# Deeper ring of block masks between ScalarE and VectorE in the edge-sorting phase, built partly from counting-phase scratch rows

A Trainium2 kernel in raw Bass, reviewed for correctness before it was run.

## The reference

~~~python
import numpy as np
import jax
import jax.numpy as jnp
def _softmax(x, axis=-1):
    return jax.nn.softmax(x, axis=axis)
def _gelu(x):
    return jax.nn.gelu(x, approximate=True)
def _silu(x):
    return jax.nn.silu(x)
def _sigmoid(x):
    return jax.nn.sigmoid(x)
def _layernorm(x, axis=-1, eps=1e-05):
    m = jnp.mean(x, axis=axis, keepdims=True)
    v = jnp.var(x, axis=axis, keepdims=True)
    return (x - m) / jnp.sqrt(v + eps)
def _scatter_add(tgt, idx, src, axis=0):
    return tgt.at[idx].add(src)
def _segment_sum(src, seg, n):
    return jax.ops.segment_sum(src, seg, n)
kernel_name = 'mk_gps_d1_gnn_r8_d74edc'
def setup_inputs(seed: int=0):
    np.random.seed(seed)
    _w = jnp.asarray
    def _rec_inputs():
        import jax
        import jax.numpy as jnp
        _gk = jax.random.key(seed)
        x = -0.0003713 + 1 * jax.random.normal(jax.random.fold_in(_gk, 1), (6250, 256), jnp.float32)
        src = jax.random.randint(jax.random.fold_in(_gk, 2), (100000,), 0, 6250, jnp.int32)
        dst = jax.random.randint(jax.random.fold_in(_gk, 3), (100000,), 0, 6250, jnp.int32)
        _o = jnp.argsort(dst, stable=True)
        src = src[_o]
        dst = dst[_o]
        return (x, src, dst)
    x, src, dst = _rec_inputs()
    def _L0_gnn_setup():
        import jax, jax.numpy as jnp
        import numpy as np
        N = 6250
        E = 200000
        F_IN = 256
        F_OUT = 256
        ALPHA = 0.2
        key = jax.random.key(seed)
        ks = jax.random.split(key, 7)
        x = jax.random.normal(ks[0], (N, F_IN), dtype=jnp.float32)
        row = jax.random.randint(ks[1], (E,), 0, N, dtype=jnp.int32)
        col = jax.random.randint(ks[2], (E,), 0, N, dtype=jnp.int32)
        W_w = jax.random.normal(ks[3], (F_IN, F_OUT), dtype=jnp.float32) / np.sqrt(F_IN).astype(np.float32)
        W_b = jax.random.normal(ks[4], (F_OUT,), dtype=jnp.float32) * 0.01
        a_w = jax.random.normal(ks[5], (2 * F_OUT,), dtype=jnp.float32) / np.sqrt(2 * F_OUT).astype(np.float32)
        a_b = jax.random.normal(ks[6], (1,), dtype=jnp.float32) * 0.01
        return {'x': x, 'W_w': W_w, 'W_b': W_b, 'a_w': a_w, 'a_b': a_b, 'row': row, 'col': col}
    _L0_gnn_all = _L0_gnn_setup()
    _L0_gnn_in = {k: v for k, v in _L0_gnn_all.items() if k in ('W_w', 'W_b', 'a_w', 'a_b')}
    del _L0_gnn_all
    def _L0_mix_setup():
        import jax, jax.numpy as jnp
        import numpy as np
        D_MODEL = 256
        NHEAD = 8
        D_HEAD = D_MODEL // NHEAD
        DIM_FF = 1024
        B, L = (4, 2048)
        LN_EPS = 1e-05
        def _layernorm(x, g, b):
            mu = jnp.mean(x, axis=-1, keepdims=True)
            var = jnp.mean((x - mu) ** 2, axis=-1, keepdims=True)
            return (x - mu) * jax.lax.rsqrt(var + LN_EPS) * g + b
        def _phi(x):
            return jnp.where(x > 0, x + 1.0, jnp.exp(x))
        key = jax.random.key(seed)
        ks = jax.random.split(key, 16)
        s_in = 1.0 / np.sqrt(D_MODEL)
        s_ff = 1.0 / np.sqrt(DIM_FF)
        inp = {'x': jax.random.normal(ks[0], (B, L, D_MODEL), dtype=jnp.float32), 'Wq': jax.random.normal(ks[1], (D_MODEL, D_MODEL), dtype=jnp.float32) * s_in, 'bq': jnp.zeros((D_MODEL,), jnp.float32), 'Wk': jax.random.normal(ks[2], (D_MODEL, D_MODEL), dtype=jnp.float32) * s_in, 'bk': jnp.zeros((D_MODEL,), jnp.float32), 'Wv': jax.random.normal(ks[3], (D_MODEL, D_MODEL), dtype=jnp.float32) * s_in, 'bv': jnp.zeros((D_MODEL,), jnp.float32), 'Wo': jax.random.normal(ks[4], (D_MODEL, D_MODEL), dtype=jnp.float32) * s_in, 'bo': jnp.zeros((D_MODEL,), jnp.float32), 'W1': jax.random.normal(ks[5], (D_MODEL, DIM_FF), dtype=jnp.float32) * s_in, 'b1': jnp.zeros((DIM_FF,), jnp.float32), 'W2': jax.random.normal(ks[6], (DIM_FF, D_MODEL), dtype=jnp.float32) * s_ff, 'b2': jnp.zeros((D_MODEL,), jnp.float32), 'ln1_g': jnp.ones((D_MODEL,), jnp.float32), 'ln1_b': jnp.zeros((D_MODEL,), jnp.float32), 'ln2_g': jnp.ones((D_MODEL,), jnp.float32), 'ln2_b': jnp.zeros((D_MODEL,), jnp.float32)}
        return inp
    _L0_mix_all = _L0_mix_setup()
    _L0_mix_in = {k: v for k, v in _L0_mix_all.items() if k in ('Wq', 'bq', 'Wk', 'bk', 'Wv', 'bv', 'Wo', 'bo', 'W1', 'b1', 'W2', 'b2', 'ln1_g', 'ln1_b', 'ln2_g', 'ln2_b')}
    del _L0_mix_all
    def _L0_ffn_setup():
        import jax, jax.numpy as jnp
        import numpy as np
        E, D, H, TOP_K = (6, 256, 256, 2)
        ROUTER_H = D // 2
        key = jax.random.key(seed)
        ks = jax.random.split(key, 12)
        s = 1.0 / np.sqrt(D)
        sh = 1.0 / np.sqrt(H)
        sr = 1.0 / np.sqrt(ROUTER_H)
        return {'features': jax.random.normal(ks[0], (8, 512, D), dtype=jnp.float32), 'router_w1': jax.random.uniform(ks[1], (D, ROUTER_H), jnp.float32, -s, s), 'router_b1': jnp.zeros((ROUTER_H,), jnp.float32), 'router_w2': jax.random.uniform(ks[2], (ROUTER_H, E), jnp.float32, -sr, sr), 'router_b2': jnp.zeros((E,), jnp.float32), 'expert_w1': jax.random.uniform(ks[3], (E, D, H), jnp.float32, -s, s), 'expert_b1': jnp.zeros((E, H), jnp.float32), 'expert_w2': jax.random.uniform(ks[4], (E, H, H), jnp.float32, -sh, sh), 'expert_b2': jnp.zeros((E, H), jnp.float32), 'expert_w3': jax.random.uniform(ks[5], (E, H, D), jnp.float32, -sh, sh), 'expert_b3': jnp.zeros((E, D), jnp.float32)}
    _L0_ffn_all = _L0_ffn_setup()
    _L0_ffn_in = {k: v for k, v in _L0_ffn_all.items() if k in ('router_w1', 'router_b1', 'router_w2', 'router_b2', 'expert_w1', 'expert_b1', 'expert_w2', 'expert_b2', 'expert_w3', 'expert_b3')}
    del _L0_ffn_all
    return {'x': x, 'src': src, 'dst': dst, 'L0_gnn_W_w': _L0_gnn_in['W_w'], 'L0_gnn_W_b': _L0_gnn_in['W_b'], 'L0_gnn_a_w': _L0_gnn_in['a_w'], 'L0_gnn_a_b': _L0_gnn_in['a_b'], 'L0_mix_Wq': _L0_mix_in['Wq'], 'L0_mix_bq': _L0_mix_in['bq'], 'L0_mix_Wk': _L0_mix_in['Wk'], 'L0_mix_bk': _L0_mix_in['bk'], 'L0_mix_Wv': _L0_mix_in['Wv'], 'L0_mix_bv': _L0_mix_in['bv'], 'L0_mix_Wo': _L0_mix_in['Wo'], 'L0_mix_bo': _L0_mix_in['bo'], 'L0_mix_W1': _L0_mix_in['W1'], 'L0_mix_b1': _L0_mix_in['b1'], 'L0_mix_W2': _L0_mix_in['W2'], 'L0_mix_b2': _L0_mix_in['b2'], 'L0_mix_ln1_g': _L0_mix_in['ln1_g'], 'L0_mix_ln1_b': _L0_mix_in['ln1_b'], 'L0_mix_ln2_g': _L0_mix_in['ln2_g'], 'L0_mix_ln2_b': _L0_mix_in['ln2_b'], 'L0_ffn_router_w1': _L0_ffn_in['router_w1'], 'L0_ffn_router_b1': _L0_ffn_in['router_b1'], 'L0_ffn_router_w2': _L0_ffn_in['router_w2'], 'L0_ffn_router_b2': _L0_ffn_in['router_b2'], 'L0_ffn_expert_w1': _L0_ffn_in['expert_w1'], 'L0_ffn_expert_b1': _L0_ffn_in['expert_b1'], 'L0_ffn_expert_w2': _L0_ffn_in['expert_w2'], 'L0_ffn_expert_b2': _L0_ffn_in['expert_b2'], 'L0_ffn_expert_w3': _L0_ffn_in['expert_w3'], 'L0_ffn_expert_b3': _L0_ffn_in['expert_b3']}
def reference(x, src, dst, L0_gnn_W_w, L0_gnn_W_b, L0_gnn_a_w, L0_gnn_a_b, L0_mix_Wq, L0_mix_bq, L0_mix_Wk, L0_mix_bk, L0_mix_Wv, L0_mix_bv, L0_mix_Wo, L0_mix_bo, L0_mix_W1, L0_mix_b1, L0_mix_W2, L0_mix_b2, L0_mix_ln1_g, L0_mix_ln1_b, L0_mix_ln2_g, L0_mix_ln2_b, L0_ffn_router_w1, L0_ffn_router_b1, L0_ffn_router_w2, L0_ffn_router_b2, L0_ffn_expert_w1, L0_ffn_expert_b1, L0_ffn_expert_w2, L0_ffn_expert_b2, L0_ffn_expert_w3, L0_ffn_expert_b3):
    import jax
    import jax.numpy as jnp
    def _L0_gnn_ref(x, W_w, W_b, a_w, a_b, row, col):
        import jax, jax.numpy as jnp
        import numpy as np
        N = 6250
        E = 200000
        F_IN = 256
        F_OUT = 256
        ALPHA = 0.2
        Wh = x @ W_w + W_b
        f_dst_part = Wh @ a_w[:F_OUT]
        f_row_part = Wh @ a_w[F_OUT:]
        e = f_dst_part[col] + f_row_part[row] + a_b[0]
        e = jnp.where(e > 0, e, ALPHA * e)
        m = jax.ops.segment_max(e, row, num_segments=N)
        ex = jnp.exp(e - m[row])
        denom = jax.ops.segment_sum(ex, row, num_segments=N)
        att = ex / denom[row]
        h_prime = jax.ops.segment_sum(att[:, None] * Wh[col], row, num_segments=N)
        return jax.nn.relu(h_prime)
    def _L0_mix_ref(x, Wq, bq, Wk, bk, Wv, bv, Wo, bo, W1, b1, W2, b2, ln1_g, ln1_b, ln2_g, ln2_b):
        import jax, jax.numpy as jnp
        import numpy as np
        D_MODEL = 256
        NHEAD = 8
        D_HEAD = D_MODEL // NHEAD
        DIM_FF = 1024
        B, L = (4, 2048)
        LN_EPS = 1e-05
        def _layernorm(x, g, b):
            mu = jnp.mean(x, axis=-1, keepdims=True)
            var = jnp.mean((x - mu) ** 2, axis=-1, keepdims=True)
            return (x - mu) * jax.lax.rsqrt(var + LN_EPS) * g + b
        def _phi(x):
            return jnp.where(x > 0, x + 1.0, jnp.exp(x))
        Bq, Lq, _ = x.shape
        q = (x @ Wq + bq).reshape(Bq, Lq, NHEAD, D_HEAD)
        k = (x @ Wk + bk).reshape(Bq, Lq, NHEAD, D_HEAD)
        v = (x @ Wv + bv).reshape(Bq, Lq, NHEAD, D_HEAD)
        q_phi = _phi(q)
        k_phi = _phi(k)
        kv = jnp.einsum('blhd,blhe->bhde', k_phi, v)
        k_sum = k_phi.sum(axis=1)
        z = 1.0 / (jnp.einsum('blhd,bhd->blh', q_phi, k_sum) + 1e-06)
        out = jnp.einsum('blhd,bhde,blh->blhe', q_phi, kv, z)
        out = out.reshape(Bq, Lq, D_MODEL) @ Wo + bo
        x = _layernorm(x + out, ln1_g, ln1_b)
        ff = jax.nn.relu(x @ W1 + b1) @ W2 + b2
        x = _layernorm(x + ff, ln2_g, ln2_b)
        return x
    def _L0_ffn_ref(features, router_w1, router_b1, router_w2, router_b2, expert_w1, expert_b1, expert_w2, expert_b2, expert_w3, expert_b3):
        import jax, jax.numpy as jnp
        import numpy as np
        E, D, H, TOP_K = (6, 256, 256, 2)
        ROUTER_H = D // 2
        rh = jax.nn.relu(features @ router_w1 + router_b1)
        expert_logits = jax.nn.softmax(rh @ router_w2 + router_b2, axis=-1)
        top_w, top_i = jax.lax.top_k(expert_logits, TOP_K)
        routing_weights = jax.nn.softmax(top_w, axis=-1)
        h1 = jax.nn.relu(jnp.einsum('bsd,edh->bseh', features, expert_w1) + expert_b1)
        h2 = jax.nn.relu(jnp.einsum('bseh,ehf->bsef', h1, expert_w2) + expert_b2)
        expert_out = jnp.einsum('bsef,efo->bseo', h2, expert_w3) + expert_b3
        sel = jnp.take_along_axis(expert_out, top_i[:, :, :, None], axis=2)
        combined = jnp.sum(sel * routing_weights[..., None], axis=2)
        return combined
    xn = _layernorm(x, axis=-1)
    x = x + _L0_gnn_ref(xn, L0_gnn_W_w, L0_gnn_W_b, L0_gnn_a_w, L0_gnn_a_b, src, dst) + _L0_mix_ref(xn[None], L0_mix_Wq, L0_mix_bq, L0_mix_Wk, L0_mix_bk, L0_mix_Wv, L0_mix_bv, L0_mix_Wo, L0_mix_bo, L0_mix_W1, L0_mix_b1, L0_mix_W2, L0_mix_b2, L0_mix_ln1_g, L0_mix_ln1_b, L0_mix_ln2_g, L0_mix_ln2_b)[0]
    x = x + _L0_ffn_ref(_layernorm(x, axis=-1)[None], L0_ffn_router_w1, L0_ffn_router_b1, L0_ffn_router_w2, L0_ffn_router_b2, L0_ffn_expert_w1, L0_ffn_expert_b1, L0_ffn_expert_w2, L0_ffn_expert_b2, L0_ffn_expert_w3, L0_ffn_expert_b3)[0]
    return x
_drawn_inputs = setup_inputs
def setup_inputs(seed=0):
    import zlib
    import numpy as np
    out = dict(_drawn_inputs(seed))
    spreads = {'L0_mix_bq': (0.0, 0.8),
     'L0_mix_bk': (0.0, 0.8),
     'L0_mix_bv': (0.0, 0.1),
     'L0_mix_bo': (0.0, 0.1),
     'L0_mix_b1': (0.0, 0.1),
     'L0_mix_b2': (0.0, 0.1),
     'L0_mix_ln1_g': (1.0, 0.2),
     'L0_mix_ln1_b': (0.0, 0.1),
     'L0_mix_ln2_g': (1.0, 0.2),
     'L0_mix_ln2_b': (0.0, 0.1),
     'L0_ffn_router_b1': (0.0, 0.393),
     'L0_ffn_router_b2': (0.0, 0.1),
     'L0_ffn_expert_b1': (0.0, 0.8),
     'L0_ffn_expert_b2': (0.0, 0.557),
     'L0_ffn_expert_b3': (0.0, 0.1)}
    factors = {'L0_gnn_W_b': 8.0, 'L0_mix_Wq': 8.0, 'L0_mix_Wk': 8.0, 'L0_mix_Wv': 6.726}
    for name, (base, spread) in spreads.items():
        noise = np.random.default_rng([zlib.crc32(name.encode()), seed]).standard_normal(out[name].shape)
        drawn = base * np.exp(spread * noise) if base else spread * noise
        out[name] = jnp.asarray(drawn.astype(out[name].dtype))
    for name, factor in factors.items():
        out[name] = (out[name] * factor).astype(out[name].dtype)
    return out
~~~

## The kernel before

This version passed the check below.

Parts that the change does not touch are left out, as marked.

~~~python
import concourse.bass as bass
from concourse import mybir
from contextlib import ExitStack
F32 = mybir.dt.float32
I32 = mybir.dt.int32
U32 = mybir.dt.uint32
ALU = mybir.AluOpType
ACT = mybir.ActivationFunctionType
AX = mybir.AxisListType
N, D, E = 6250, 256, 100000
R = 125
RW = R + 1
NT = N // R
CH = 2 * R
NC = N // CH
L = 128
COLS = -(-E // L)
GT = 4
GS = GT * L
NG = 250
assert NG >= (E - NT) // GS + NT and NG % 10 == 0 and NT * R == N and NC * 2 == NT
SLOTS = NG * GS
WROW = D + 2
FF, RH, NX = 1024, 128, 6
HD = 32
FAR = 2.0e6
NOROW = 200.0
FEW, SOME = 5, 10
STAGE = 17
PER = 10
SC_IT = COLS // (2 * STAGE)
assert NT % SOME == 0 and NT % FEW == 0
assert SC_IT * 2 * STAGE == COLS
def at(step, k=1, off=0):
    it, per, j = step
    return it * (per * k) + (j * k + off)
def wait(eng, sem, value):
    if not isinstance(value, int) or value > 0:
# ... lines 39 to 57 left out
def gps_kernel(nc, x, src, dst, gW, gWb, ga, gab, Wq, bq, Wk, bk, Wv, bv, Wo, bo, W1, b1, W2, b2,
               l1g, l1b, l2g, l2b, rw1, rb1, rw2, rb2, ew1, eb1, ew2, eb2, ew3, eb3, out):
    table = nc.dram_tensor("wh_table", [N, WROW], F32, kind="Internal").ap()
    slots = nc.dram_tensor("sorted_slots", [SLOTS, 2], I32, kind="Internal").ap()
    with ExitStack() as ctx:
        def sb(name, shape, dt=F32):
            return ctx.enter_context(nc.sbuf_tensor(name, shape, dt))
        def sem(name):
            return ctx.enter_context(nc.semaphore(name))
        bank = [ctx.enter_context(nc.psum_tensor(f"bank{i}", [128, 512], F32)) for i in range(8)]
        xn = sb("xn", [R, NT, D])
        iota_row = sb("iota_row", [L, RW])
        ident = sb("ident", [128, 128])
        ones = sb("ones", [128, 128])
        iota8 = sb("iota8", [128, 8])
        eps = sb("eps", [128, 1])
# ... lines 74 to 77 left out
        shift = sb("shift", [128, 1])
        group_block = sb("group_block", [1, NG], I32)
        rstd_all = sb("rstd_all", [R, NT])
        acc_mem = sb("acc_mem", [128, NT * WROW])
# ... lines 82 to 84 left out
        AREA = 26000
# ... lines 86 to 109 left out
        kv_bd = take(2, 128)
        ks_bd = take(2, 128)
        xnT = take(2, 2, CH)
        qe, qr, phiq, att = (take(2, CH) for _ in range(4))
        den_s = qe
        y1 = take(2, 2, D)
        x1 = take(2, 2, D)
        x1T = take(2, CH)
        xs = take(2, 2, D)
        hT = take(8, CH)
        stats = take(2, 2, 6)
        mv = take(2, 2, 2)
        lv = take(2, 2)
        rs = take(2, 2)
        GRAPH = 15900
        take = carve(GRAPH)
        w_gk = take(2, 512)
        w_v = take(2, D)
        bias_g, bias_k, bias_v = (take(D) for _ in range(3))
        a_dst, a_src = take(D), take(D)
        ab = take(1)
        kb = take(2, D)
        ke = take(2, D)
        kr = take(2, D)
        vaug = take(2, 2, R + 4)
        whs = take(2, WROW)
        diag_mask = take(128)
        tri = take(128)
        scratch, scratch2 = take(D), take(D)
        fdiag = take(128)
        held_vector = sem("held_vector")
        held_gpsimd = sem("held_gpsimd")
        def hold(eng):
            eng.sem_inc(held_gpsimd if eng is nc.gpsimd else held_vector, 1)
        def rows(t):
            return xn[:, bass.ds(t, 1), :].rearrange("p a b -> p (a b)")
        hflat = hT.rearrange("p a b -> p (a b)")
        sts = hflat[0:R, 0:NT * 6].rearrange("p (t s) -> p t s", s=6)
        mvs = sb("mvs_mem", [R, 2 * NT])[:, :].rearrange("p (t s) -> p t s", s=2)
        iota_blk, tot, cnt, off, ngf, tmp50, gend = (take(NT) for _ in range(7))
        gcol, neg1 = take(1), take(1)
        few_blks, few_tots = take(FEW), take(FEW)
        fr_one = take(2)
        int50 = take(NT).bitcast(I32)
        iota_g, gcmp = take(NG)[0:NT, :], take(NG)[0:NT, :]
        stage_pos = take(2, STAGE).bitcast(I32)
        stage_pay = take(2, STAGE, 2).bitcast(I32)
        srcf, blk, q0, posf, cmp, cum, onesl = srt[0:7]
        ring = [acc_mem[:, i * COLS:(i + 1) * COLS] for i in range(9, 15)]
        dists, masks, cums = ring[0:2], ring[2:4], ring[4:6]
        pay = srt_mem[:, 7 * COLS:9 * COLS].bitcast(I32).rearrange("p (c k) -> p c k", k=2)
        srci = q0.bitcast(I32)
        dsti = cum.bitcast(I32)
        posi = blk.bitcast(I32)
        edges_in = sem("edges_in")
        prefilled = sem("prefilled")
        consts = sem("consts")
        const_step = sem("const_step")
        w_in = sem("w_in")
        x_in = [sem(f"x_in{i}") for i in range(NC)]
        rank_step = sem("rank_step")
        mask_dist = sem("mask_dist")
        mask_ready = sem("mask_ready")
        scanned = sem("scanned")
        placed = sem("placed")
        count_step = sem("count_step")
        prefix_done = sem("prefix_done")
        gcmp_ready = sem("gcmp_ready")
        gmap_done = sem("gmap_done")
        pos_ready = sem("pos_ready")
        staged = sem("staged")
        scattered = [sem(f"scattered{i}") for i in range(2)]
        ln_step = sem("ln_step")
        var_ready = sem("var_ready")
        sd_ready = sem("sd_ready")
        xn_ready = sem("xn_ready")
        p_tp = sem("p_tp")
        p_tc = sem("p_tc")
        p_wk = sem("p_wk")
        p_kb = sem("p_kb")
        p_free = sem("p_free")
        p_ke = sem("p_ke")
        p_kv = sem("p_kv")
        p_kvd = sem("p_kvd")
        p_wh = sem("p_wh")
        p_row = sem("p_row")
        p_out = [sem(f"p_out{i}") for i in range(2)]
        kvb = sem("kvb")
        sh_diag = sem("sh_diag")
        sh_pe = sem("sh_pe")
        sh_step = sem("sh_step")
        m_xt = sem("m_xt")
        m_xc = sem("m_xc")
        m_q = sem("m_q")
        m_qa = sem("m_qa")
        m_phi = sem("m_phi")
        m_nd = sem("m_nd")
        m_att = sem("m_att")
        m_den = sem("m_den")
# ... lines 209 to 238 left out
        with nc.Block() as block:
            @block.sync
            def _(sp):
# ... lines 242 to 248 left out
                with sp.Fori(0, NC) as it:
                    for j in range(2):
                        t = (it, 2, j)
                        sp.wait_ge(p_row, at(t, 1, 1))
                        sp.dma_start(table[bass.ds(at(t, R), R), :], whs[0:R, j, :]).then_inc(p_out[j], 16)
                for j in range(2):
                    sp.wait_ge(p_out[j], 16 * NC)
            @block.gpsimd
            def _(g):
                empty = area[:, 0:2000].rearrange("p (s k) -> p s k", k=2)
                g.memset(empty[:, :, 0:1].bitcast(I32), 0).then_inc(const_step, 1)
                g.memset(empty[:, :, 1:2], NOROW).then_inc(const_step, 1)
                g.wait_ge(const_step, 2)
                g.dma_start(slots.rearrange("(p s) k -> p (s k)", p=128), area[:, 0:2 * SLOTS // 128].bitcast(I32)).then_inc(prefilled, 16)
                g.iota(iota_row[:, :], pattern=[[1, RW]], base=0, channel_multiplier=0, allow_small_or_imprecise_dtypes=True)
                g.iota(iota_blk[:, :], pattern=[[1, NT]], base=0, channel_multiplier=0, allow_small_or_imprecise_dtypes=True)
                g.iota(iota_g[:, :], pattern=[[1, NG]], base=0, channel_multiplier=0, allow_small_or_imprecise_dtypes=True)
                g.iota(iota8[:, :], pattern=[[1, 8]], base=0, channel_multiplier=0, allow_small_or_imprecise_dtypes=True)
                g.memset(ones[:, :], 1.0).then_inc(const_step, 1)
                g.memset(ident[:, :], 0.0).then_inc(const_step, 1)
                g.wait_ge(const_step, 4)
                g.affine_select(out=ident[:, :], in_=ident[:, :], compare_op=ALU.not_equal, fill=1.0, base=0,
                                pattern=[[-1, 128]], channel_multiplier=1)
                g.wait_ge(prefilled, 16)
                g.affine_select(out=tri, in_=ones[:, :], compare_op=ALU.is_gt, fill=0.0, base=0,
                                pattern=[[1, 128]], channel_multiplier=-1)
                heads = diag_mask.rearrange("p (h e) -> p h e", h=4)
                g.affine_select(out=heads, in_=ones[:, :].rearrange("p (h e) -> p h e", h=4), compare_op=ALU.is_ge,
                                fill=0.0, base=0, pattern=[[-HD, 4], [0, HD]], channel_multiplier=1).then_inc(const_step, 1)
                g.wait_ge(const_step, 5)
# ... lines 279 to 286 left out
                def scatter(it, first):
                    for s in range(2):
# ... lines 289 to 291 left out
                        col = it * (2 * STAGE) + s * STAGE
                        g.tensor_copy(stage_pos[:, s, :], posi[:, bass.ds(col, STAGE)])
                        g.tensor_copy(stage_pay[:, s, :, :], pay[:, bass.ds(col, STAGE), :]).then_inc(staged, 1)
                        g.wait_ge(staged, it * 2 + s + 1)
                        hold(g)
                        for c in range(STAGE):
                            g.indirect_dma_start(out=slots, out_offset=bass.IndirectOffsetOnAxis(ap=stage_pos[:, s, c:c + 1], axis=0),
                                                 in_=stage_pay[:, s, c, :], in_offset=None,
                                                 bounds_check=SLOTS - 1, oob_is_err=False).then_inc(scattered[s], 16)
# ... lines 301 to 306 left out
            def _(dve):
                V = nc.vector
                n = [0]
                def step(ins):
                    n[0] += 1
                    ins.then_inc(rank_step, 1)
                    dve.wait_ge(rank_step, n[0])
                dve.wait_ge(edges_in, 64)
                dve.wait_ge(consts, 1)
                V.memset(srcf, float(N))
                step(V.memset(pay, 0))
                last = E - (L - 1) * COLS
                V.tensor_copy(srcf[0:96, :], srci[0:96, :])
                V.tensor_copy(pay[0:96, :, 0], dsti[0:96, :])
                V.tensor_copy(srcf[96:128, 0:last], srci[96:128, 0:last])
                V.tensor_copy(pay[96:128, 0:last, 0], dsti[96:128, 0:last])
                V.tensor_copy(srcf[96:127, last:COLS], srci[96:127, last:COLS])
                step(V.tensor_copy(pay[96:127, last:COLS, 0], dsti[96:127, last:COLS]))
                step(V.tensor_scalar(cum.bitcast(I32), srcf, 0.5, 1.0 / R, ALU.add, ALU.mult))
                step(V.tensor_copy(q0, cum.bitcast(I32)))
                step(V.scalar_tensor_tensor(cmp, q0, float(R), srcf, ALU.mult, ALU.is_gt))
                step(V.tensor_tensor(blk, q0, cmp, ALU.subtract))
                step(V.scalar_tensor_tensor(pay.bitcast(F32)[:, :, 1], blk, -float(R), srcf, ALU.mult, ALU.add))
                V.memset(onesl, 1.0)
                step(V.tensor_copy(few_blks, iota_blk[:, 0:FEW]))
                with dve.Fori(0, NT // FEW) as a:
                    for j, unread in enumerate((cmp, cum, posf, q0, srcf)):
                        last = V.tensor_scalar(unread, blk, few_blks[:, j:j + 1], None, ALU.is_equal, ALU.add, accum_out=few_tots[:, j:j + 1])
                    last.then_inc(count_step, 1)
                    dve.wait_ge(count_step, a * 3 + 1)
                    hold(dve)
                    V.tensor_copy(tot[:, bass.ds(a * FEW, FEW)], few_tots).then_inc(count_step, 1)
                    V.tensor_scalar(few_blks, few_blks, float(FEW), None, ALU.add).then_inc(count_step, 1)
                    dve.wait_ge(count_step, a * 3 + 3)
                V.memset(posf, FAR)
                dve.wait_ge(prefix_done, 1)
                step(V.tensor_scalar(cnt[:, :], bank[7][:, 0:NT], float(GS - 1), None, ALU.add))
                step(V.tensor_scalar(int50[:, :], cnt[:, :], 0.5, 1.0 / GS, ALU.add, ALU.mult))
                step(V.tensor_copy(ngf[:, :], int50[:, :]))
                step(V.scalar_tensor_tensor(tmp50[:, :], ngf[:, :], float(GS), cnt[:, :], ALU.mult, ALU.is_gt))
                step(V.tensor_tensor(ngf[:, :], ngf[:, :], tmp50[:, :], ALU.subtract))
                step(V.tensor_tensor_scan(gend[:, :], onesl[:, 0:NT], ngf[:, :], 0.0, ALU.mult, ALU.add))
                step(V.tensor_tensor(tmp50[:, :], gend[:, :], ngf[:, :], ALU.subtract))
                step(V.scalar_tensor_tensor(off[:, :], tmp50[:, :], float(GS), bank[6][:, 0:NT], ALU.mult, ALU.add))
                step(V.tensor_tensor(tmp50[:, :], gend[:, :], ident[:, 0:NT], ALU.mult))
                step(V.tensor_reduce(gcol[:, :], tmp50[:, :], AX.X, ALU.add))
                V.tensor_scalar(gcmp[:, :], iota_g[:, :], gcol[0:NT, :], None, ALU.is_ge).then_inc(gcmp_ready, 1)
                dve.wait_ge(gmap_done, 1)
                V.tensor_scalar(group_block[:, :], bank[5][0:1, 0:NG], float(NT - 1), None, ALU.min)
                def scan(b, j):
                    dve.wait_ge(mask_ready, at(b, 1, 1))
                    wait(dve, placed, at(b, 1, -1))
                    V.tensor_tensor_scan(cums[j % 2], onesl, masks[j % 2], off[:, bass.ds(at(b), 1)], ALU.mult, ALU.add).then_inc(scanned, 1)
                def place(b, j):
                    dve.wait_ge(scanned, at(b, 1, 1))
                    wait(dve, placed, at(b))
                    hold(dve)
                    V.copy_predicated(posf, masks[j % 2].bitcast(I32), cums[j % 2]).then_inc(placed, 1)
                def scan_place(it, count, ahead):
                    for j in range(count):
                        if j + 1 < count or ahead:
                            scan((it, SOME, j + 1), j + 1)
                        place((it, SOME, j), j)
                scan((0, SOME, 0), 0)
                scan_place(0, SOME, True)
                with dve.Fori(1, NT // SOME - 1) as it:
                    scan_place(it, SOME, True)
                scan_place(NT // SOME - 1, SOME, False)
                dve.wait_ge(placed, NT)
                V.tensor_scalar(posi, posf, -1.0, None, ALU.add).then_inc(pos_ready, 1)
                for i in range(NC):
                    dve.wait_ge(x_in[i], 16)
                with dve.Fori(0, NT) as t:
                    V.bn_stats(sts[:, bass.ds(t, 1), :].rearrange("p a b -> p (a b)"),
                               xn[:, bass.ds(t, 1), :].rearrange("p a b -> p (a b)")).then_inc(ln_step, 1)
                dve.wait_ge(ln_step, NT)
                step(V.tensor_tensor(mvs[:, :, 0], sts[:, :, 1], sts[:, :, 4], ALU.add))
                V.tensor_tensor(mvs[:, :, 1], sts[:, :, 1], sts[:, :, 4], ALU.subtract)
                step(V.tensor_scalar(mvs[:, :, 0], mvs[:, :, 0], 0.5, None, ALU.mult))
                step(V.tensor_tensor(rstd_all[:, :], mvs[:, :, 1], mvs[:, :, 1], ALU.mult))
                step(V.tensor_scalar(rstd_all[:, :], rstd_all[:, :], D / 4.0, None, ALU.mult))
                step(V.tensor_tensor(rstd_all[:, :], rstd_all[:, :], sts[:, :, 2], ALU.add))
                step(V.tensor_tensor(rstd_all[:, :], rstd_all[:, :], sts[:, :, 5], ALU.add))
                V.tensor_scalar(mvs[:, :, 1], rstd_all[:, :], 1.0 / D, None, ALU.mult).then_inc(var_ready, 1)
                dve.wait_ge(sd_ready, 1)
                step(V.reciprocal(rstd_all[:, :], rstd_all[:, :]))
                dve.wait_ge(w_in, 16 * len(loads))
                def normalise(t, j):
                    wait(dve, p_tp, at(t, 1, -1))
                    V.tensor_scalar(xs[0:R, 0, j, :], rows(at(t)), mvs[:, bass.ds(at(t), 1), 0], rstd_all[:, bass.ds(at(t), 1)],
                                    ALU.subtract, ALU.mult).then_inc(xn_ready, 1)
                def proj(t, j):
                    prod, vb = bank[2 + j], bank[4 + j]
                    dve.wait_ge(p_wk, at(t, 1, 1))
                    wait(dve, p_kvd, at(t, 1, -1))
                    V.tensor_tensor(kb[0:R, j, :], prod[0:R, D:2 * D], bias_k[0:R, :], ALU.add).then_inc(p_kb, 1)
                    wait(dve, p_out[j], at((t[0], 1, 0), 16))
                    V.tensor_tensor(whs[0:R, j, 0:D], prod[0:R, 0:D], bias_g[0:R, :], ALU.add).then_inc(p_wh, 1)
                    V.tensor_tensor(vaug[0:R, j, :, 0:128], vb[0:R, 0:D].rearrange("p (h e) -> p h e", h=2),
                                    bias_v[0:R, :].rearrange("p (h e) -> p h e", h=2), ALU.add).then_inc(p_free, 1)
                    dve.wait_ge(p_wh, at(t, 2, 1))
                    V.tensor_tensor_reduce(scratch[0:R, :], whs[0:R, j, 0:D], a_src[0:R, :], 1.0, 0.0, ALU.mult, ALU.add,
                                           accum_out=fr_one[0:R, j:j + 1])
                    V.tensor_tensor_reduce(scratch2[0:R, :], whs[0:R, j, 0:D], a_dst[0:R, :], 1.0, 0.0, ALU.mult, ALU.add,
                                           accum_out=whs[0:R, j, D:D + 1]).then_inc(p_row, 1)
                    dve.wait_ge(p_row, at(t, 1, 1))
                    hold(dve)
                    V.tensor_copy(fd[:, bass.ds(at(t), 1)], whs[0:R, j, D:D + 1])
                    V.tensor_copy(fr[:, bass.ds(at(t), 1)], fr_one[0:R, j:j + 1]).then_inc(p_wh, 1)
                    dve.wait_ge(p_ke, at(t, 1, 1))
                    V.scalar_tensor_tensor(kb[0:R, j, :], ke[0:R, j, :], 1.0, kr[0:R, j, :], ALU.min, ALU.add).then_inc(p_kv, 1)
                for j in range(2):
                    normalise((0, 2, j), j)
                normalise((0, 2, 2), 0)
                proj((0, 2, 0), 0)
                normalise((0, 2, 3), 1)
                proj((0, 2, 1), 1)
                with dve.Fori(1, NC - 1) as it:
                    for j in range(2):
                        normalise((it, 2, j + 2), j)
                        proj((it, 2, j), j)
                for j in range(2):
                    proj((NC - 1, 2, j), j)
                dve.wait_ge(p_wh, 2 * NT)
                step(V.tensor_reduce(neg1[0:R, :], fd[:, :], AX.X, ALU.min))
                V.tensor_scalar(fdiag[0:R, 0:R], ident[0:R, 0:R], neg1[0:R, :], None, ALU.mult).then_inc(sh_diag, 1)
                dve.wait_ge(p_kvd, NT)
                for h in range(2):
                    V.tensor_tensor(kv_bd[:, h, :], bank[6 + h][:, 0:128], diag_mask, ALU.mult)
                    last_i = V.tensor_scalar(ks_bd[:, h, :], diag_mask, bank[6 + h][:, 128:129], None, ALU.mult)
                last_i.then_inc(kvb, 1)
                dve.wait_ge(sh_pe, 1)
                step(V.tensor_reduce(gcol[:, :], bank[2][:, 0:R], AX.X, ALU.min))
                step(V.tensor_scalar(shift[:, :], gcol[:, :], -1.0, 1.0, ALU.mult, ALU.add))
                step(V.tensor_scalar(fr[:, :], fr[:, :], ab[0:R, :], None, ALU.add))
                V.tensor_scalar(fr_c[:, :], fr[:, :], shift[0:R, :], None, ALU.subtract).then_inc(m_shift, 1)
            @block.scalar
            def _(act):
                A = nc.scalar
                act.wait_ge(prefilled, 16)
                for to, frm in loads:
                    act.dma_start(to, frm, allow_slow_non_contiguous=True).then_inc(w_in, 16)
                act.wait_ge(consts, 1)
                act.wait_ge(count_step, 1)
                def mask(it, h):
                    for j in range(2):
                        b = (it, SOME, h + j)
                        wait(act, mask_ready, at(b, 1, -1))
                        A.activation(dists[j % 2], blk, ACT.Abs, bias=iota_blk[:, bass.ds(at(b), 1)], scale=-1.0).then_inc(mask_dist, 1)
                    for j in range(2):
                        b = (it, SOME, h + j)
                        act.wait_ge(mask_dist, at(b, 1, 1))
                        wait(act, placed, at(b, 1, -1))
                        A.activation(masks[j % 2], dists[j % 2], ACT.Relu, bias=ones[:, 0:1], scale=-1.0).then_inc(mask_ready, 1)
                for h in range(0, SOME, 2):
                    mask(0, h)
                with act.Fori(1, NT // SOME) as it:
                    for h in range(0, SOME, 2):
                        mask(it, h)
                act.wait_ge(var_ready, 1)
                A.activation(rstd_all[:, :], mvs[:, :, 1], ACT.Sqrt, bias=eps[0:R, :]).then_inc(sd_ready, 1)
                def proj(t, j):
                    act.wait_ge(p_tp, at(t, 1, 1))
                    wait(act, p_wk, at(t, 1, -1))
                    A.copy(xnT[:, j, :, 0:R], bank[j][:, 0:2 * R].rearrange("p (k n) -> p k n", k=2)).then_inc(p_tc, 1)
                def keys(t, j):
                    act.wait_ge(p_kb, at(t, 1, 1))
                    wait(act, p_kv, at(t, 1, -1))
                    A.activation(ke[0:R, j, :], kb[0:R, j, :], ACT.Exp)
                    A.activation(kr[0:R, j, :], kb[0:R, j, :], ACT.Relu).then_inc(p_ke, 1)
                proj((0, 2, 0), 0)
                proj((0, 2, 1), 1)
                keys((0, 2, 0), 0)
                with act.Fori(1, NC) as it:
                    proj((it, 2, 0), 0)
                    keys((it, 2, -1), 1)
                    proj((it, 2, 1), 1)
                    keys((it, 2, 0), 0)
                keys((NC, 2, -1), 1)
            @block.tensor
            def _(pe):
                T = nc.tensor
                pe.wait_ge(consts, 1)
                pe.wait_ge(count_step, 3 * NT // FEW)
                T.matmul(bank[6][:, 0:NT], tri, tot[:, :], start=True, stop=True)
                T.matmul(bank[7][:, 0:NT], ones[:, :], tot[:, :], start=True, stop=True).then_inc(prefix_done, 1)
                pe.wait_ge(gcmp_ready, 1)
                T.matmul(bank[5][:, 0:NG], ones[0:NT, :], gcmp[:, :], start=True, stop=True).then_inc(gmap_done, 1)
                pe.wait_ge(pos_ready, 1)
                pe.wait_ge(w_in, 16 * len(loads))
                def transposes(t, j):
                    pe.wait_ge(xn_ready, at(t, 1, 1))
                    wait(pe, p_tc, at(t, 1, -1))
                    for k in range(2):
                        last = T.transpose(bank[j][:, k * R:(k + 1) * R],
                                           xs[0:R, 0, j, k * 128:(k + 1) * 128], ident[0:R, 0:R])
                    last.then_inc(p_tp, 1)
                def products(t, j):
                    pe.wait_ge(p_tc, at(t, 1, 1))
                    wait(pe, p_free, at(t, 1, -1))
                    for k in range(2):
                        T.matmul(bank[2 + j][0:R, :], xnT[:, j, k, 0:R], w_gk[:, k, :], start=(k == 0), stop=(k == 1))
                        last = T.matmul(bank[4 + j][0:R, 0:D], xnT[:, j, k, 0:R], w_v[:, k, :], start=(k == 0), stop=(k == 1))
# ... lines 510 to 530 left out
                pe.wait_ge(p_free, NT)
                T.matmul(bank[2][:, 0:R], ones[0:R, :], fdiag[0:R, 0:R], start=True, stop=True).then_inc(sh_pe, 1)
                pe.wait_ge(kvb, 1)
        take = carve(GRAPH)
# ... lines 535 to 546 left out
        e1, e2, e3, e4 = (take(2, GT) for _ in range(4))
        payi = payr.bitcast(I32)
        XT, QE, US = (0, 3), 1, 2
        OB, AB, HB = 4, 5, (6, 7)
# ... lines 551 to 567 left out
        with nc.Block() as block:
            @block.sync
            def _(sp):
                def load(s, j):
                    wait(sp, a_s, at(s, 1, -4))
                    sp.dma_start(payi[:, j % 5, :, :].rearrange("p t k -> p (t k)"),
                                 slots[bass.ds(at(s, GS), GS), :].rearrange("(p t) k -> p (t k)", t=GT)).then_inc(pay_in[j % 5], 16)
                together(sp, [(0, load)])
            @block.gpsimd
            def _(g):
                g.memset(acc_mem[:, :], 0.0).then_inc(acc_zero, 1)
                def gather(s, j):
# ... lines 580 to 582 left out
                    for t in range(GT):
                        g.indirect_dma_start(out=gath[:, j % 5, t, :], out_offset=None, in_=table,
                                             in_offset=bass.IndirectOffsetOnAxis(ap=payi[:, j % 5, t, 0:1], axis=0),
                                             bounds_check=N - 1, oob_is_err=False).then_inc(gathered[j % 5], 16)
                together(g, [(0, gather)])
            @block.vector
            def _(dve):
                V = nc.vector
# ... lines 591 to 609 left out
                def group_peak(s, j):
                    b = j % 2
                    dve.wait_ge(p_xt, at(s, 1, 1))
                    V.tensor_reduce(gmax[0:R, b:b + 1], bank[XT[j % 2]][0:R, :], AX.X, ALU.max).then_inc(d_m, 1)
                    dve.reg_load(blocks[j % 4], group_block[0:1, bass.ds(at(s), 1)])
                    r = block_of(j)
                    wait(dve, p_q, at(s, 1, -1))
                    hold(dve)
                    V.tensor_copy(frm[0:R, b, 0:1], fr[:, bass.ds(r, 1)])
                def row_score(s, j):
                    b = j % 2
                    r = block_of(j)
                    dve.wait_ge(d_m, at(s, 5, 1))
                    V.tensor_tensor(gt[0:R, b:b + 1], gmax[0:R, b:b + 1], fr_c[:, bass.ds(r, 1)], ALU.add).then_inc(d_m, 1)
                def row_leaky(s, j):
                    b = j % 2
                    dve.wait_ge(d_m, at(s, 5, 2))
                    V.scalar_tensor_tensor(gl[0:R, b:b + 1], gt[0:R, b:b + 1], 0.2, gt[0:R, b:b + 1], ALU.mult, ALU.max).then_inc(d_m, 1)
                def new_max(s, j):
# ... lines 629 to 631 left out
                    wait(dve, d_frm, at(s))
                    V.tensor_tensor(frm[0:R, b, 1:2], gl[0:R, b:b + 1], mrun[0:R, bass.ds(r, 1)], ALU.max).then_inc(d_m, 1)
                def old_less_new(s, j):
                    b = j % 2
                    r = block_of(j)
                    dve.wait_ge(d_m, at(s, 5, 4))
                    wait(dve, a_alpha, at(s, 1, -1))
                    V.tensor_tensor(gd[0:R, b:b + 1], mrun[0:R, bass.ds(r, 1)], frm[0:R, b, 1:2], ALU.subtract).then_inc(d_m, 1)
                def keep_max(s, j):
                    b = j % 2
                    r = block_of(j)
                    dve.wait_ge(d_m, at(s, 5, 5))
                    hold(dve)
                    V.tensor_copy(mrun[0:R, bass.ds(r, 1)], frm[0:R, b, 1:2]).then_inc(d_frm, 1)
                def score_sum(s, j):
                    b = j % 2
# ... lines 648 to 664 left out
                def gather_up(s, j):
# ... lines 666 to 669 left out
                    wait(dve, d_acc, at(s))
                    row = acc[:, bass.ds(r, 1), :].rearrange("p a b -> p (a b)")
                    V.scalar_tensor_tensor(row, row, alpha[0:R, j % 5:j % 5 + 1], bank[US][0:R, 0:WROW], ALU.mult, ALU.add).then_inc(d_acc, 1)
                def norm_in(c, k, bias):
                    mine = m_ln[k]
                    dve.wait_ge(mine, at(c, 4, 1))
                    V.tensor_tensor(y1[0:R, k, :, :], y1[0:R, k, :, :], bias[0:R, :].unsqueeze(1).to_broadcast([R, 2, D]), ALU.add).then_inc(mine, 1)
                    dve.wait_ge(mine, at(c, 4, 2))
                    for r in range(2):
# ... lines 679 to 721 left out
                def feed_norm(c, j):
                    norm_out(c, 1, y1[0:R, 1, :, :], g2, be2).then_inc(m_y, 1)
                    dve.wait_ge(m_y, at(c, 1, 1))
                    both_rows = xn[:, bass.ds(at(c, 2), 2), :]
                    V.tensor_tensor(both_rows, both_rows, y1[0:R, 1, :, :], ALU.add).then_inc(m_x, 1)
                def prepare(c, j):
                    for r in range(2):
                        t = at(c, 2, r)
                        last_p = V.tensor_scalar(xs[0:R, j, r, :], rows(t), mvs[:, bass.ds(t, 1), 0], rstd_all[:, bass.ds(t, 1)],
                                                 ALU.subtract, ALU.mult)
                    last_p.then_inc(m_xs, 1)
# ... lines 733 to 758 left out
            def _(act):
                A = nc.scalar
# ... lines 761 to 771 left out
                def apart(s, j):
# ... lines 773 to 775 left out
                    for t in range(GT):
                        last = A.activation(dist[:, b, t, :], iota_row[:, :], ACT.Abs, bias=payr[:, j % 5, t, 1:2], scale=-1.0)
                    last.then_inc(a_dist, 1)
                def weigh(s, j):
# ... lines 780 to 783 left out
                    for t in range(GT):
                        last = A.activation(sm[:, b, t, :], dist[:, b, t, :], ACT.Exp, bias=e4[:, b, t:t + 1], scale=-10000.0)
                    last.then_inc(a_s, 1)
                def attend_in(c, j):
# ... lines 788 to 790 left out
                def attend_q(c, j):
# ... lines 792 to 794 left out
                    for m in range(2):
                        A.activation(qe[:, m, :], bank[AB][:, m * CH:(m + 1) * CH], ACT.Exp, bias=bias_q[:, m:m + 1])
                    for m in range(2):
                        last = A.activation(qr[:, m, :], bank[AB][:, m * CH:(m + 1) * CH], ACT.Relu, bias=bias_q[:, m:m + 1])
                    last.then_inc(m_qa, 1)
                def root(c, k):
                    act.wait_ge(m_va[k], at(c, 1, 1))
                    wait(act, m_x1 if k == 0 else m_y, at(c))
                    A.activation(lv[0:R, k, :], mv[0:R, k, :, 1], ACT.Ln, bias=eps[0:R, :]).then_inc(m_lv[k], 1)
                    act.wait_ge(m_lv[k], at(c, 1, 1))
                    A.activation(rs[0:R, k, :], lv[0:R, k, :], ACT.Exp, scale=-0.5).then_inc(m_rs[k], 1)
                def denominators(c):
                    act.wait_ge(m_nd, at(c, 1, 1))
                    wait(act, m_att, at(c))
                    A.activation(den_s, bank[HB[1]][:, 0:2 * CH].rearrange("p (m n) -> p m n", m=2), ACT.Identity,
                                 bias=small[:, :]).then_inc(m_den, 1)
                def feed_in(c, j):
                    act.wait_ge(m_t1, at(c, 1, 1))
                    wait(act, m_h, at(c, 4))
                    A.copy(x1T, bank[HB[0]][:, 0:2 * CH].rearrange("p (k n) -> p k n", k=2)).then_inc(m_tc1, 1)
                def hidden(c, p):
                    act.wait_ge(m_h, at(c, 4, p + 1))
                    wait(act, m_ff, at(c))
                    for i in range(2):
                        f = 2 * p + i
                        last = A.activation(hT[:, f, :], bank[HB[p % 2]][:, i * CH:(i + 1) * CH], ACT.Relu, bias=bias_1[:, f:f + 1])
                    last.then_inc(m_hc, 1)
                def mixer(slot, c, j, more):
# ... lines 823 to 845 left out
            def _(pe):
                T = nc.tensor
# ... lines 848 to 1022 left out
        with nc.Block() as block:
            @block.sync
            def _(sp):
                def store(c, j):
                    sp.wait_ge(k_o, at(c, NX, NX))
                    sp.dma_start(out[bass.ds(at(c, CH), CH), :].rearrange("(t p) d -> p t d", p=R), res[0:R, j, :, :]).then_inc(out_sem[j], 16)
                chunks(sp, lambda: None, store, store)
                sp.wait_ge(out_sem[0], 16 * (NC // 2 + 1))
                sp.wait_ge(out_sem[1], 16 * (NC // 2))
            @block.vector
            def _(dve):
                V = nc.vector
# ... lines 1035 to 1042 left out
                def features(c, j):
                    wait(dve, k_base, at(c, 1, -1))
                    for r in range(2):
                        last = V.tensor_scalar(x2[0:R, j, r, :], acc[:, bass.ds(at(c, 2, r), 1), 0:D].rearrange("p a b -> p (a b)"),
                                               rec[0:R, bass.ds(at(c, 2, r), 1)], 0.0, ALU.mult, ALU.max)
                    last.then_inc(f_st, 1)
                    dve.wait_ge(f_st, at(c, 3, 1))
                    V.tensor_tensor(x2[0:R, j, :, :], x2[0:R, j, :, :], xn[:, bass.ds(at(c, 2), 2), :], ALU.add).then_inc(f_st, 1)
                    dve.wait_ge(f_st, at(c, 3, 2))
                    for r in range(2):
# ... lines 1053 to 1128 left out
            def _(act):
                A = nc.scalar
# ... lines 1131 to 1133 left out
                act.wait_ge(w3_in, 16 * len(loads3))
                def relu2(src_bank, to, bias, e, done):
                    for m in range(2):
                        last = A.activation(to[:, m, :], src_bank[:, m * CH:(m + 1) * CH], ACT.Relu, bias=bias[:, 2 * e + m:2 * e + m + 1])
                    last.then_inc(done, 1)
                def up(c, e):
# ... lines 1140 to 1146 left out
                def root(c):
                    act.wait_ge(f_va, at(c, 1, 1))
                    wait(act, f_rdy, at(c))
                    A.activation(lv3[0:R, :], mv3[0:R, :, 1], ACT.Ln, bias=eps[0:R, :]).then_inc(f_lv, 1)
                    act.wait_ge(f_lv, at(c, 1, 1))
                    A.activation(rs3[0:R, :], lv3[0:R, :], ACT.Exp, scale=-0.5).then_inc(f_rs, 1)
                def ft(c, j):
                    act.wait_ge(t_ft, at(c, 1, 1))
                    wait(act, t_h1, at(c, NX, -NX))
                    A.copy(featT[:, j, :, :], bank[6][:, 0:2 * CH].rearrange("p (k n) -> p k n", k=2)).then_inc(c_ft, 1)
                def rhid(c):
                    act.wait_ge(t_r, at(c, 1, 1))
                    wait(act, t_lg, at(c))
                    A.activation(rh, bank[7][:, 0:CH], ACT.Relu, bias=b_r1).then_inc(c_rh, 1)
                def exps(c):
                    act.wait_ge(k_lm, at(c, 1, 1))
# ... lines 1163 to 1198 left out
            def _(pe):
                T = nc.tensor
# ... lines 1201 to 1285 left out
_INS = ['x', 'src', 'dst', 'L0_gnn_W_w', 'L0_gnn_W_b', 'L0_gnn_a_w', 'L0_gnn_a_b', 'L0_mix_Wq', 'L0_mix_bq', 'L0_mix_Wk',
# ... lines 1287 to 1290 left out
_OUTS = [((N, D), 'float32')]
def kernel(**inputs):
# ... lines 1293 to 1298 left out
    for name in _INS:
        a = _np.ascontiguousarray(inputs[name])
        arrays[f"in_{name}_dram"] = a
        args.append(nc.dram_tensor(f"in_{name}_dram", a.shape, _mybir.dt.from_np(a.dtype), kind="ExternalInput").ap())
    for i, (shape, dtype) in enumerate(_OUTS):
        dt = _mybir.dt.from_np(_np.dtype(dtype))
        args.append(nc.dram_tensor(f"out_{i}_dram", shape, dt, kind="ExternalOutput").ap())
# ... lines 1306 to 1309 left out
~~~

## The change

The sort phase builds one 0/1 mask per row block on ScalarE; VectorE turns each mask into running positions with a scan and a predicated copy. The change lets ScalarE run up to five masks ahead instead of two. Two slots come from the spare part of `acc_mem` and three are the rows `cmp`, `cum` and `q0`, which are free once counting is over. ScalarE therefore starts after the whole counting loop, and its reuse wait on `placed` is relaxed to match five slots.

~~~diff
--- before.py
+++ after.py
@@ -155,9 +155,10 @@
         stage_pos = take(2, STAGE).bitcast(I32)
         stage_pay = take(2, STAGE, 2).bitcast(I32)
         srcf, blk, q0, posf, cmp, cum, onesl = srt[0:7]
         ring = [acc_mem[:, i * COLS:(i + 1) * COLS] for i in range(9, 15)]
-        dists, masks, cums = ring[0:2], ring[2:4], ring[4:6]
+        dists, cums = ring[0:2], ring[2:4]
+        masks = ring[4:6] + [cmp, cum, q0]
         pay = srt_mem[:, 7 * COLS:9 * COLS].bitcast(I32).rearrange("p (c k) -> p c k", k=2)
         srci = q0.bitcast(I32)
         dsti = cum.bitcast(I32)
         posi = blk.bitcast(I32)
@@ -355,14 +356,14 @@
                 V.tensor_scalar(group_block[:, :], bank[5][0:1, 0:NG], float(NT - 1), None, ALU.min)
                 def scan(b, j):
                     dve.wait_ge(mask_ready, at(b, 1, 1))
                     wait(dve, placed, at(b, 1, -1))
-                    V.tensor_tensor_scan(cums[j % 2], onesl, masks[j % 2], off[:, bass.ds(at(b), 1)], ALU.mult, ALU.add).then_inc(scanned, 1)
+                    V.tensor_tensor_scan(cums[j % 2], onesl, masks[j % 5], off[:, bass.ds(at(b), 1)], ALU.mult, ALU.add).then_inc(scanned, 1)
                 def place(b, j):
                     dve.wait_ge(scanned, at(b, 1, 1))
                     wait(dve, placed, at(b))
                     hold(dve)
-                    V.copy_predicated(posf, masks[j % 2].bitcast(I32), cums[j % 2]).then_inc(placed, 1)
+                    V.copy_predicated(posf, masks[j % 5].bitcast(I32), cums[j % 2]).then_inc(placed, 1)
                 def scan_place(it, count, ahead):
                     for j in range(count):
                         if j + 1 < count or ahead:
                             scan((it, SOME, j + 1), j + 1)
@@ -446,19 +447,19 @@
                 act.wait_ge(prefilled, 16)
                 for to, frm in loads:
                     act.dma_start(to, frm, allow_slow_non_contiguous=True).then_inc(w_in, 16)
                 act.wait_ge(consts, 1)
-                act.wait_ge(count_step, 1)
+                act.wait_ge(count_step, 3 * NT // FEW)
                 def mask(it, h):
                     for j in range(2):
                         b = (it, SOME, h + j)
                         wait(act, mask_ready, at(b, 1, -1))
                         A.activation(dists[j % 2], blk, ACT.Abs, bias=iota_blk[:, bass.ds(at(b), 1)], scale=-1.0).then_inc(mask_dist, 1)
                     for j in range(2):
                         b = (it, SOME, h + j)
                         act.wait_ge(mask_dist, at(b, 1, 1))
-                        wait(act, placed, at(b, 1, -1))
-                        A.activation(masks[j % 2], dists[j % 2], ACT.Relu, bias=ones[:, 0:1], scale=-1.0).then_inc(mask_ready, 1)
+                        wait(act, placed, at(b, 1, -4))
+                        A.activation(masks[(h + j) % 5], dists[j % 2], ACT.Relu, bias=ones[:, 0:1], scale=-1.0).then_inc(mask_ready, 1)
                 for h in range(0, SOME, 2):
                     mask(0, h)
                 with act.Fori(1, NT // SOME) as it:
                     for h in range(0, SOME, 2):
~~~

## The check

The check is the build for the chip, then a run in the instruction-level simulator with its race detector on. The run must end, and the outputs must be finite and agree with the reference within bounds. The ways it can end:

A. it passes
B. a data race: two accesses to the same memory (SBUF, PSUM or DRAM) that nothing orders, a PSUM bank conflict among them
C. a semaphore race: a wait that different increments can meet, or an increment or clear that is not ordered with a wait and can change what the wait sees
D. deadlock or hang: instructions wait on each other for ever, whether the build finds the cycle, the simulator stops, or the run times out
E. NaN or inf turns up in an output or on the way
F. wrong values: finite, but they differ from the reference by more than the check allows
G. a read of memory that was never written or still holds another tile's data, or an access out of bounds
H. the build refuses the kernel: no space, an operand or instruction that the hardware rules do not allow, or a check of the builder such as low-precision accumulation
I. the chip stops the program with an error

## The review, before the run

Constants: `NT` = 50, `FEW` = 5, `SOME` = 10, `COLS` = 782. Write b for the block number, `at(b)` = it*10 + j.

**Least trusted place: the borrowed rows `cmp`, `cum`, `q0`.**
- They carry other data earlier. `srci` and `dsti` are views of `q0` and `cum`, the rank steps use all three, and the counting loop dumps unused outputs into `(cmp, cum, posf, q0, srcf)`.
- ScalarE now waits `count_step, 3 * NT // FEW` = 150 // 5 = 30. Each of the ten trips gives three increments: the last compare, the `tot` copy and the `few_blks` update. So 30 is reached only when the last trip's final instruction completes.
- The compares into `cmp`, `cum` and `q0` carry no increment, but they precede the incrementing `srcf` compare on the same in-order engine. The version that passed relies on the same pattern elsewhere: `ke` is published by the increment on `kr`.
- The old `wait_ge(count_step, 1)` would have raced here, and it was replaced.
- After the loop, of the `COLS`-wide rows the visible VectorE code touches only `posf`, `onesl`, the rings, and later `blk` as `posi`. The scatter reads `posi` and `pay`. Nothing shown reads the borrowed rows again.
- The edge DMAs into `q0` and `cum` are covered by `dve.wait_ge(edges_in, 64)`, and transitively by `count_step`.

**Slot indices.** ScalarE writes `masks[(h + j) % 5]`; VectorE reads `masks[j % 5]`. The period of 10 is a multiple of 5, so both equal b mod 5. The look-ahead call `scan((it, SOME, 10), 10)` gives slot 0, which is also right for the next trip's block 0. `place` uses the same slot as its `scan`.

**Reuse of a mask slot.**
- Mask b overwrites mask b−5. The wait `placed, at(b, 1, -4)` asks for b−4 increments, which means blocks 0 to b−5 are placed.
- `place(b-5)` itself waits `scanned` at b−4, so the scan's read is over too. The bound is exact: −3 would only be stricter, −5 would be wrong.
- For b = 0 to 4 the value is not positive and the wait is skipped. Slots 0 and 1 are fresh ring memory; slots 2 to 4 are the rows covered by 30.

**`dists` and `cums` stay two deep.**
- Dist b waits `mask_ready` at b−1, so mask b−2, the last reader of that slot, is complete.
- Scan b waits `placed` at b−1, so `place(b-2)` has finished with `cums[b % 2]`.
- The permuted ring views remain disjoint: 0–1 dists, 2–3 cums, 4–5 masks. The ring ends at 15*782 = 11730 of 12900 columns.

**Semaphores.**
- Two mask instructions may now be in flight, both incrementing `mask_ready`. They are on one in-order engine, as `mask_dist` increments already were. `placed` increments remain serialised by `wait(dve, placed, at(b))`.
- Totals are 50 for `mask_dist`, `mask_ready`, `scanned` and `placed` over the peeled trips and the loops.

**Deadlock.**
- The counting loop needs nothing from ScalarE, so the later start closes no cycle. `prefix_done` depends only on `count_step` 30 and TensorE.
- At scan b+1, VectorE has completed places 0 to b−1, so `placed` = b. Mask b+1 needs only b−3.
- Dist b+1 is issued before mask b, but needs only masks up to b−1, from the previous pair.

**Other hazards.**
- `posi` overwrites `blk` after `placed` reaches 50, which implies mask 49 and hence dist 49 has read `blk`.
- The borrowed rows come from the same `srt` list as `blk` and `posf`, already used as full-width operands here. `q0.bitcast(I32)` is already in use, so the bitcast predicate is legal.
- All rows start at partition 0, so the quadrant hold and hang rules in the Trainium skill's "VectorE: DVE Perf Modes" page do not apply.
- No PSUM access changes. The arithmetic is identical: masks are still exactly 0 or 1.

Residual doubt: the definition of `srt_mem` and a few GpSimd lines are not shown, so an unseen user of these rows cannot be fully excluded. The ring starting at index 9, right after seven rows and the two rows of `pay`, fits `srt_mem` being the front of `acc_mem`.

Chances: A 93%, B 3%, C 1%, D 1%, E 0.3%, F 0.7%, G 0.3%, H 0.5%, I 0.2%.

Forecast: A.

## The result

The version passed the check.

## Which parts matter

Each of these was run through the same check:

- the change without its part at lines 359 to 359 (from `V.tensor_tensor_scan(cums[j % 2], onesl, masks[j % 2], off[:, bass.ds(`) of the kernel before: failed with a data race ("RaceCondition: Single-core race (core 0) / WRITE(acc_mem) without proper synchronization with prior op READ(acc_mem) which is DVE instruction #102, but this WRITE is only synchronized with DVE instructions through #101. / Prior Instruction I-505 : DVE TensorScalarPtr wait:S[placed]>=1 out=[dt.float32@acc_mem_set+8602:[[12900, 128], [1, 782]]] in=[dt.float32@acc_mem_set+4692:[[12900, 128], [1, 782]], dt.float32@area_set+22333:[[26000, 128], [1, 1]], dt.float32@acc_mem_set+10166:[[12900, 128], [1, 782]]] op0=AluOpType.mult reverse0=False op1=AluOpType.add ")
- the change without its part at lines 364 to 364 (from `V.copy_predicated(posf, masks[j % 2].bitcast(I32), cums[j % 2]).then_i`) of the kernel before: failed with a data race ("RaceCondition: Single-core race (core 0) / READ(acc_mem) without proper synchronization with prior op WRITE(acc_mem) which is Activation instruction #33, but this READ is only synchronized with Activation instructions through #29. / Prior Instruction I-1092 : ACT Activation wait:S[placed]>=1 out=[dt.float32@acc_mem_set+10166:[[12900, 128], [1, 782]]] in=[dt.float32@acc_mem_set+7820:[[12900, 128], [1, 782]], dt.float32@ones_set:[[128, 128], [1, 1]], -1, 0] func=ActivationFunctionType.Relu  update:S[mask_ready]++1")
- the change without its part at lines 459 to 460 (from `wait(act, placed, at(b, 1, -1))`) of the kernel before: failed with a data race ("RaceCondition: Single-core race (core 0) / WRITE(sorted_slots) without proper synchronization with prior op WRITE(sorted_slots) that updates scattered0 to 16, but this WRITE only waited on scattered0 >= 0. Both are SDMA packets (numbered per (queue, engine) ring, over the whole run, in the order their producers registered them): prior is packet #1 on SWDGE queue 0 (qPoolDynamic) engine 0; current is packet #3 on SWDGE queue 0 (qPoolDynamic) engine 0: same ring (engine 0), but no packet from #1 up to (not including) #3 carries DMB or WB, and a bit on the ")

## Why

The change holds because ScalarE's writer index and VectorE's two reader indices moved together, the relaxed reuse wait still covers each slot, and ScalarE's start moved past the counting loop. Write b for the block number; `at(b, 1, off)` then equals b + off.

**Slot index.** ScalarE fills `masks[(h + j) % 5]`. The scan and the copy both read `masks[j % 5]`. `SOME` is 10, a multiple of 5, so every index is b mod 5, including the look-ahead `scan((it, SOME, j + 1), j + 1)` at j = 9.

**Reuse.** Mask b overwrites mask b−5. `wait(act, placed, at(b, 1, -4))` asks for b−4 copies, so `place(b-5)` is done. That copy waited on `scanned`, so the scan's read of the slot is over too. An offset of −5 would let mask b overtake `place(b-5)` (not run).

**Run with the old scan index.** The reported reader waits `S[placed]>=1`, writes 8602 = 11·782, which is `cums[0]`, and reads 10166 = 13·782, which is `masks[0]`. A scan waits for b−1, so this is scan 2, reading slot 0 instead of slot 2. Mask 5 rewrites slot 0 after one copy. VectorE's order is scan 0, scan 1, place 0, scan 2, so that copy comes just before scan 2 and does not cover it. This fits "only synchronized with DVE instructions through #101" against #102.

**Run with the old copy index.** The reported write waits `S[placed]>=1`, reads 7820 = 10·782, which is `dists[1]`, and writes 10166. That is mask 5. ScalarE issues two distances and then two masks, so if mask 5 is #33, mask 3 is #29. Place 2 follows scan 3, which waited for mask 3. So the reader is place 2, on slot 0 instead of slot 2, and nothing orders it with mask 5.

**Run with the old writer lines.** ScalarE then fills only slots 0 and 1, while the readers walk through five. Slots 2 to 4 keep what counting left in `cmp`, `cum` and `q0`, and slots 0 and 1 often hold another block's mask. The old wait is the stricter one, and the reported race is not in the ring. It is two scatter packets writing `sorted_slots`, and the scatter code is unchanged. The likely reading is that wrong masks gave repeated positions, and the scatter here relies on the rows it writes being different. The message does not print the positions, so this step is inferred.

**Borrowed rows.** The counting loop writes `cmp`, `cum` and `q0` as unread outputs on every trip. Masks 2 to 4 skip the `placed` wait, because b−4 is not positive. At this first fill, only `act.wait_ge(count_step, 3 * NT // FEW)` protects these rows. Its value is 30, and ten trips of three increments reach it only at the last instruction of the last trip. With the old value 1, mask 2 could be written into `cmp` while later compares still write there (not run).

**Placement.** In the first message `onesl` is at 4692 = 6·782, so `srt[6]` is row 6 of `acc_mem`. This agrees with the ring starting at row 9, clear of the borrowed rows.

**Distances and positions.** Two slots still suffice for `dists` and `cums`. Dist b waits for mask b−2, the last reader of its slot. Scan b waits for `place(b-2)`.

**Not settled.** No run isolates the `count_step` wait, the reuse offset or the choice of borrowed rows. Nothing shown measures whether the deeper ring saves time.

## On a chip

The pass shows ordering and values in the simulator, not time on a chip. ScalarE now starts its masks only after all counting, and whether the longer run-ahead repays that is open. This rests on the code alone; no chip run or timing is shown.

## The review in hindsight

The forecast was right. Two steps decided it. One showed that writer and both readers agree on b mod 5, with 10 a multiple of 5. The other worked out that `placed, at(b, 1, -4)` means blocks 0 to b−5 are placed and their scans read. The two runs with one reader index left old fail at exactly this point: one reader takes its slot mod 2 while mask 5 rewrites slot 0.

The review put its least trust in the borrowed rows and closed that with 30 = 10 trips of three increments. No run tests that wait alone, so the argument stands on the code.

Its residual doubt was where `srt_mem` lies and whether a few GpSimd lines not shown use these rows. It guessed the front of `acc_mem` from the ring starting at index 9, and the offset 4692 in the first failing run agrees. No real flaw is visible in its steps.

## What to carry to other kernels

When a ring between two engines is deepened, check that the writer, every reader and the reuse wait all use the new depth: here an old index in one reader became a race. Check also that the loop period is a multiple of the depth, so that an index taken from the loop step stays in phase across trips. A writer left on the old depth may show up far downstream; here it surfaced as two scatter packets colliding in DRAM, in code that had not changed.
